# A change to a kernel

A Trainium2 kernel in Tile. Each change is traced through the code before it is run; then its result is given, and at the end why.

## The inputs

The reference program's inputs, by name, type and shape:

~~~text
x: float32 [16, 1024, 256]
adj: int32 [16, 1024, 1024]
L0_gnn_W: float32 [256, 256]
L0_gnn_a: float32 [4, 128]
L1_gnn_W: float32 [256, 256]
L1_gnn_a_src: float32 [4, 64]
L1_gnn_a_dst: float32 [4, 64]
L2_gnn_W: float32 [4, 256, 64]
L2_gnn_a_src: float32 [4, 5, 64]
L2_gnn_a_dst: float32 [4, 5, 64]
L2_gnn_bias: float32 [4, 64]
L2_gnn_ln_gamma: float32 [4, 64]
L2_gnn_ln_beta: float32 [4, 64]
L3_gnn_W: float32 [256, 256]
L3_gnn_a: float32 [1, 512]
~~~

## The kernel

This version passes the check below. Parts that the changes do not touch are left out, as marked.

~~~python
import math
from contextlib import ExitStack
import concourse.bass as bass
import concourse.tile as tile
from concourse import mybir
from concourse.masks import make_identity
from concourse._compat import with_exitstack
F32 = mybir.dt.float32
BF16 = mybir.dt.bfloat16
I32 = mybir.dt.int32
I16 = mybir.dt.int16
FP8 = mybir.dt.float8e4
# ... lines 13 to 16 left out
AX = mybir.AxisListType
P = 128
# ... lines 19 to 40 left out
):
    nc = tc.nc
    B, N, F = x.shape
    H, T, HO = a_src_2.shape
    NB = N // P
# ... lines 46 to 49 left out
    HEADS = (H, H, H, 1)
    NSRC = (H, H, T * H, 1)
    VW = F + T * H
    const = ctx.enter_context(tc.tile_pool(name="const", bufs=1))
    state = ctx.enter_context(tc.tile_pool(name="state", bufs=1))
    work = ctx.enter_context(tc.tile_pool(name="work", bufs=3))
    small = ctx.enter_context(tc.tile_pool(name="small", bufs=4))
    ps_t = ctx.enter_context(tc.tile_pool(name="ps_t", bufs=2, space=bass.MemoryType.PSUM))
    ps_o = ctx.enter_context(tc.tile_pool(name="ps_o", bufs=2, space=bass.MemoryType.PSUM))
    ps_m = ctx.enter_context(tc.tile_pool(name="ps_m", bufs=2, space=bass.MemoryType.PSUM))
    ident = const.tile([P, P], F32, name="ident")
    make_identity(nc, ident)
    neg_half = const.tile([P, H], F32, name="neg_half")
# ... lines 63 to 69 left out
        nc.sync.dma_start(t, bass.AP(tensor=src.tensor, offset=src.offset + offset, ap=[[0, P]] + dims))
        return t
    wa, wd = [], []
    for layer in range(4):
        wa.append(const.tile([P, KC, F + NSRC[layer]], F32, name=f"wa{layer}"))
        wd.append(const.tile([P, KC, NSRC[layer]], F32, name=f"wd{layer}"))
# ... lines 76 to 82 left out
    with tc.tile_pool(name="prep", bufs=3) as prep:
# ... lines 84 to 115 left out
    hT = state.tile([P, KC, N], F32, name="hT")
    v_all = [state.tile([P, NB, VW], F32, name=f"v{i}") for i in range(2)]
    att = state.tile([P, NB, F], F32, name="att")
# ... lines 119 to 121 left out
        for nb in range(NB):
# ... lines 123 to 127 left out
    def mask(nb: int, op):
        nc.vector.tensor_scalar(neg_m[:, nb, :], adj_c[:, nb, :], 0.0, MASKED, op, ALU.mult)
    def prepare(layer: int, nb: int, xt: bass.AP):
        cols = slice(nb * P, (nb + 1) * P)
        st = small.tile([P, nc.vector.BN_STATS_DIM], F32, name="st")
# ... lines 133 to 135 left out
        rs = small.tile([P, 2], F32, name="rs")
        nc.vector.tensor_scalar_add(rs[:, 0:1], mv[:, 1:2], 1e-5)
        nc.gpsimd.tensor_tensor(rs[:, 1:2], rs[:, 0:1], neg_half[:, 0:1], ALU.pow)
        hn = work.tile([P, F], F32, name="hn")
        nc.vector.tensor_scalar(hn, xt, mv[:, 0:1], rs[:, 1:2], ALU.subtract, ALU.mult)
        ph = ps_m.tile([P, HALF], F32, name="pm")
# ... lines 142 to 144 left out
        width = F + NSRC[layer]
        pv = ps_m.tile([P, HALF], F32, name="pm")
# ... lines 147 to 162 left out
        n, slope = len(heads), SLOPE[layer]
        width = F // HEADS[layer]
# ... lines 165 to 167 left out
        z, m, c1, c2 = (c[:, i, :n] for i in range(4))
# ... lines 169 to 192 left out
        for nb in range(NB):
# ... lines 194 to 201 left out
            po = ps_o.tile([P, HALF], F32, name="po")
            sums = small.tile([P, H], F32, name="sums")
            attend(layer, logits, mx[:, :n], v_all[layer % 2][:, nb, F : F + n], po, heads, sums)
            inv = small.tile([P, H], F32, name="inv")
# ... lines 206 to 212 left out
    def attention_by_type(pool, finish):
        v = v_all[0]
        for h in range(H):
# ... lines 216 to 218 left out
            for nb in range(NB):
# ... lines 220 to 234 left out
                po = ps_o.tile([P, HALF], F32, name="po")
                sums = small.tile([P, H], F32, name="sums")
                attend(2, [lt], mx[:, 0:1], None, po, [h], sums)
                inv = small.tile([P, H], F32, name="inv")
# ... lines 239 to 241 left out
        for nb in range(NB):
# ... lines 243 to 249 left out
    def finish_2(nb: int):
        by_head = lambda ap: ap.rearrange("p (h d) -> p h d", h=H)
        wide = lambda ap: ap.unsqueeze(2).to_broadcast([P, H, HO])
# ... lines 253 to 259 left out
        sq = work.tile([P, F], F32, name="sq")
# ... lines 261 to 269 left out
    def graph(b, nxt):
# ... lines 271 to 279 left out
        for nb in range(NB):
            mask(nb, ALU.is_equal)
        for nb in range(NB):
            prepare(0, nb, x_in[:, nb, :])
        with tc.tile_pool(name="l0", bufs=1) as pool:
# ... lines 285 to 287 left out
        with tc.tile_pool(name="l1", bufs=1) as pool:
            attention(1, pool, finish_1)
        with tc.If(has_types > 0) as cmp:
            with tc.tile_pool(name="l2t", bufs=1) as pool:
                attention_by_type(pool, finish_2)
        with cmp.Else():
            with tc.tile_pool(name="l2", bufs=1) as pool:
                attention(2, pool, finish_2)
        for nb in range(NB):
# ... lines 297 to 299 left out
        def finish_3(nb: int):
            y = work.tile([P, F], F32, name="y")
            nc.gpsimd.tensor_add(y, att[:, nb, :], x_cur[:, nb, :])
            nc.sync.dma_start(out[bass.ds(b, 1), nb * P : (nb + 1) * P, :].rearrange("o p f -> p (o f)"), y)
        with tc.tile_pool(name="l3", bufs=1) as pool:
            attention(3, pool, finish_3)
    load_adj(0)
    load_x(0)
    with tc.For_i(0, B - 1) as b:
        graph(b, b + 1)
    graph(B - 1, None)
# ... lines 311 to 342 stand in the diff
PAIRS = 3
NEAR = 60.0
M_PE = 350.0
M_ACT = 0.0
M_DVE = 300.0
MARGIN = {"PE": M_PE, "ACT": M_ACT, "DVE": M_DVE}
PE_LATE = 210.0
ACT_LATE = 160.0
# ... lines 351 to 356 left out
class Plan:
    def __init__(self):
        self.free = dict.fromkeys(("PE", "ACT", "DVE", "POOL", "SP"), 0.0)
        self.now = 0.0
        self.mode = None
        self.last = None
# ... lines 363 to 366 left out
        self.last = engine
        self.free[engine] = start + busy
        self.now = start + busy + more
        for name in writes:
            self.made[name] = self.now
    def cost(self, engine: str, op: str, a: tuple, k: dict):
# ... lines 373 to 375 left out
        if engine == "PE":
            out, left = a[0], a[1]
            wide = size(left) > 64
            swap = 110.0 if self.mode not in (None, wide) else 0.0
            self.mode = wide
# ... lines 381 to 383 left out
                return swap + 57.0, PE_LATE
            return swap + max(59.0, size(out) * 0.833 + 3.0), PE_LATE
        if op == "dma_start":
            total = math.prod(a[0].shape) * mybir.dt.size(a[0].dtype)
# ... lines 388 to 395 stand in the diff
        if engine == "DVE":
            if op == "reciprocal":
                return 200.0, DVE_LATE
            if op == "bn_stats":
                return 327.0, DVE_LATE
            if op == "scalar_tensor_tensor" and n == 512 and not given:
# ... lines 402 to 412 left out
    def engine(self, eng, name: str):
        plan = self
# ... lines 415 to 456 left out
):
    nc = tc.nc
    ctx.enter_context(tc.manual_schedule())
    plan = Plan()
# ... lines 461 to 463 left out
            (nc.tensor, "PE"),
# ... lines 465 to 470 left out
    G, N, F = x.shape
    H, T, HO = a_src_2.shape
    NB = N // P
    KC = F // P
    QUAD = 4
    NQ2 = NB // 2
    SLOPE = (0.2, 0.2, 0.01, 0.2)
    HEADS = (H, H, H, 1)
    LAYERS = len(HEADS)
    WIDTH = [F // n + 2 for n in HEADS]
    VW = max(n * w for n, w in zip(HEADS, WIDTH))
    MAXN = max(HEADS)
    const = ctx.enter_context(tc.tile_pool(name="const", bufs=1))
    ident = const.tile([P, P], F32, name="ident")
    make_identity(nc, ident)
    neg_half = const.tile([P, NB], F32, name="neg_half")
    nc.vector.memset(neg_half, -0.5)
    ones = const.tile([P, P // 2], F32, name="ones")
    nc.vector.memset(ones, 1.0)
    wide_of = [const.tile([P, 2 * P // 2 + 2 * MAXN], F32, name=f"wide{k}") for k in range(3)]
# ... lines 491 to 497 stand in the diff
    wa = [const.tile([P, KC, HEADS[i], WIDTH[i]], F32, name=f"wa{i}") for i in range(LAYERS)]
    bias_r, gamma_r, beta_r = (const.tile([P, F], F32, name=n) for n in ("bias_r", "gamma_r", "beta_r"))
    graphs = ctx.enter_context(tc.tile_pool(name="graphs", bufs=LIVE))
    units = ctx.enter_context(tc.tile_pool(name="units", bufs=3))
    probs = ctx.enter_context(tc.tile_pool(name="probs", bufs=1))
    work = ctx.enter_context(tc.tile_pool(name="work", bufs=2))
    small = ctx.enter_context(tc.tile_pool(name="small", bufs=4))
    dram = ctx.enter_context(tc.tile_pool(name="dram", bufs=3, space=bass.MemoryType.DRAM))
    ps_r = ctx.enter_context(tc.tile_pool(name="ps_r", bufs=1, space=bass.MemoryType.PSUM))
    ps_o = ctx.enter_context(tc.tile_pool(name="ps_o", bufs=2, space=bass.MemoryType.PSUM))
# ... lines 508 to 519 left out
    def drop(k: int):
        banks[k] = plan.now
# ... lines 522 to 530 left out
    def free_wide():
        return max(1.0, min((t for t in wide_free if t is not None), default=0.0)) if any(t is not None for t in wide_free) else False
    def wide_bank(dt=F32):
        k = wide_free.index(min(t for t in wide_free if t is not None))
        wide_free[k] = None
        return ps_r.tile([P, 4096 // mybir.dt.size(dt)], dt, name=f"r{k}"), k
    def leave_wide(k: int):
        wide_free[k] = plan.now
    sooner = []
    folded = {}
    def weights(layer: int):
        yield "SP", lambda: layers[0][0].g.x is not None and (DELAY * layer + 1.0)
        p, slot = numerators()
# ... lines 544 to 557 left out
        for k in range(KC):
            f = slice(k * P, (k + 1) * P)
            if n > 1:
                of = (
# ... lines 562 to 574 left out
        if n == 1:
            for k in range(KC):
                yield "PE", lambda: free_bank() and max(landed, free_bank())
                pw, at = bank()
# ... lines 579 to 591 left out
    def load(g: "Graph"):
# ... lines 593 to 596 left out
        for c in range(2):
            of = x[g.b].rearrange("(q p c) f -> c p q f", p=P, c=2)[c]
            sp.dma_start(g.x[:, c * NQ2 : (c + 1) * NQ2, :], of)
        g.here = plan.now
        g.edges = graphs.tile([P, NQ2, N], BF16, name="mask")
        near = dram.tile([N, N // 2], BF16, name="near", bufs=2)
        to = near.bitcast(FP8)
# ... lines 604 to 606 left out
        for k in range(0, N, N // 4):
            yield "POOL", None
            pool.dma_start(to[k : k + N // 4, :], adj[g.b, k : k + N // 4, :])
        there = plan.now + FETCH
        for q in range(NQ2):
            yield "SP", lambda: there
            sp.dma_start(g.edges[:, q, :], near[:, q * P : (q + 1) * P], transpose=True)
        g.loaded = plan.now + 3000.0
        add(g.until + 2 * STEPS, looked_over(g), plan.now)
    def looked_over(g: "Graph"):
# ... lines 617 to 638 stand in the diff
        e.hn = []
        for i in range(2):
# ... lines 641 to 647 stand in the diff
        ph, left = bank_for(u)
        ph = ph.rearrange("p (k i n) -> p k i n", k=KC, i=2)
        for i in range(2):
# ... lines 651 to 661 stand in the diff
    def project(e, i: int):
        u = e.u
        width = u.n * (u.w + 2)
        yield "PE", lambda: u.layer in folded and free_for(u) and max(folded[u.layer], free_for(u))
        pv, left = bank_for(u)
        for k in range(KC):
            for c in range(0, P, P // 2):
                at = i * P + c
                pe.matmul(
                    pv[c : c + P // 2, :width],
                    e.hT[:, k, at : at + P // 2],
                    wa[u.layer][:, k, :, :].rearrange("p h e -> p (h e)"),
                    start=(k == 0),
                    stop=(k == KC - 1),
# ... lines 676 to 683 stand in the diff
    def prepare(u: "Unit"):
# ... lines 685 to 720 stand in the diff
                and (len(pairs) < PAIRS or not pairs[-PAIRS].left)
                and max(
                    1.0,
# ... lines 724 to 727 left out
            e = Unit()
# ... lines 729 to 734 left out
        mine = wide_of[turns_of[0] % len(wide_of)]
        turns_of[0] += 1
        diag = mine[:, P:]
        mine = mine[:, :P].rearrange("p (c m) -> p c m", c=2)
# ... lines 739 to 742 left out
        pe.matmul(pm[: P // 2, :P], mine[:, 1, :], ident)
        yield "DVE", None
        top = small.tile([2 * MAXN, 1], F32, name="top", bufs=3)
        dve.tensor_reduce(top[: 2 * n], pm[: 2 * n, :P], AX.X, ALU.max)
        drop(k)
        dve.tensor_scalar(diag[: 2 * n, : 2 * n], ident[: 2 * n, : 2 * n], top[: 2 * n], None, ALU.mult)
        yield "PE", free_bank
        pa, k = bank()
# ... lines 751 to 794 stand in the diff
            yield "PE", free_wide
# ... lines 796 to 807 stand in the diff
        pr, k = bank()
        pe.matmul(pr[: P // 2, :P], mine[:, 0, :], ident)
        yield "DVE", None
        row = small.tile([MAXN * NB, P], F32, name="row", bufs=1)
        dve.tensor_copy(row[: n * NB], pr[: n * NB, :P])
        drop(k)
        yield "SP", None
        line = dram.tile([MAXN * NB, P], F32, name="line")
# ... lines 816 to 822 stand in the diff
                over = units.tile([P, N], F32, name="rows_one", bufs=1)
            sp.dma_start(over, bass.AP(tensor=flat.tensor, offset=flat.offset + h * N, ap=[[0, P], [1, N]]))
            u.row.append((over, plan.now))
        if n == 1:
            add(u.until + LATE, last_layer(u), plan.now)
    def taken(count: int, k: int):
# ... lines 829 to 845 stand in the diff
    def numerators():
        k = p_free.index(room())
        p_free[k] = None
        p_holds[k] = 2
        return probs.tile([P, N], F32, name=f"p{k}"), k
    def leave(k: int, holds: int = 1):
# ... lines 852 to 906 stand in the diff
                key = (u, i, h)
                if any(e[:3] != key and e[:3] not in groups for e in covered[:k]):
                    continue
                if len(opened) >= 2:
# ... lines 911 to 920 stand in the diff
        return ps_o.tile([P, 512], F32, name="po")[:, : QUAD * w].rearrange("p (q e) -> p q e", q=QUAD)
    def gather():
        u, i, h, j, p, slot, _ = covered.pop(reach()[1])
        w = u.w
        if (u, i, h) not in groups:
            groups[u, i, h] = [sums_bank(w + 1), 0, len(opened)]
            opened.append(None)
        g = groups[u, i, h]
        po = g[0]
        at = h * (w + 2)
        for q in range(QUAD):
            for c in range(0, P, P // 2):
# ... lines 933 to 939 stand in the diff
                )
# ... lines 941 to 966 stand in the diff
            by = -(10**6) if u.layer < 2 else at_tile[0] + LATER
            add(by, finish(u, h, att[:, :, :w], att[:, :, w]), plan.now)
    def finish(u: "Unit", h: int, att, total):
        n, w = u.n, u.w
        at = h * (w + 2)
        wide = lambda ap: ap.unsqueeze(2).to_broadcast([P, NB, w])
        row = lambda ap: ap[:, h * w : (h + 1) * w].unsqueeze(1).to_broadcast([P, NB, w])
        xs = u.g.x[:, :, h * w : (h + 1) * w]
        eng, name = (dve, "DVE") if u is main[-1] and h >= H - BY_DVE else (pool, "POOL")
        if u.shared:
            yield "DVE", None
            dve.reciprocal(u.inv[:, h, :], total)
            yield name, None
            eng.tensor_mul(att, att, wide(u.inv[:, h, :]))
        else:
            yield name, None
        if u.layer == 2:
# ... lines 984 to 1006 stand in the diff
        finishing[0] -= 1
        u.finished[h] = plan.now
        if len(u.finished) == n:
            u.spent = True
# ... lines 1011 to 1036 stand in the diff
            plan.now = max(plan.now, there)
            for c in range(0, P, P // 2):
# ... lines 1039 to 1050 stand in the diff
            dve.reciprocal(inv, po[:, w : w + 1])
            y = work.tile([P, F], F32, name="y")
# ... lines 1053 to 1061 stand in the diff
                if j:
                    yield "PE", lambda: there(j)
                for nb in range(half):
                    adds(free[nb][0], nb, j)
            for nb in range(half):
                yield "DVE", room_for_y
                y = result(free[nb][0], nb)
                mine = len(ys) - 1
# ... lines 1070 to 1074 left out
                ys[mine] = plan.now
            first = half
        for nb in range(first, NB):
            for j in range(NB):
                t = nb // half * NB + j
                yield "PE", lambda: there(t) and (j or free_bank()) and max(there(t), 0.0 if j else free_bank()), begun + int((nb * NB + j) * PACE) + LATE_SUMS
                if j == 0:
# ... lines 1082 to 1099 stand in the diff
        g.here, g.x = 0.0, None
        g.b, g.loaded, g.done, g.left = b, False, False, NB
        layers.append([])
        for layer in range(LAYERS):
            u = Unit()
# ... lines 1105 to 1110 stand in the diff
    main = []
    fresh, live, third = list(layers), [], -3
    while fresh or live:
        t = len(main)
# ... lines 1115 to 1128 left out
        main.append(pick[2][pick[0]])
        pick[:2] = [pick[0] + 1, t]
        live = [e for e in live if e[0] < 3]
    if G > 5:
        b = G - 4
        order = [(b, 2), (b + 1, 1), (b + 2, 0), (b + 3, 0), (b + 1, 2), (b + 2, 1), (b + 3, 1), (b + 2, 2), (b + 3, 2)]
# ... lines 1135 to 1140 stand in the diff
        begins.append((turn[b, 0] - EARLY, load(us[0].g), us[0].g.until))
        for k, u in enumerate(us):
            u.past = us[k - 1] if k else None
            if u.n > 1:
                at = turn[b, k] // STEPS
                u.turn = at
                u.held = main[at - 3] if at >= 3 else None
# ... lines 1148 to 1154 stand in the diff
                    u.gate = len(main) * STEPS - HOLD
                u.until = turn[b, 2] + 2 * STEPS + STEPS // 2
                begins.append((turn[b, 2] + STEPS // 2, prepare(u), u.until))
    for layer in range(LAYERS):
        begins.append((-(10**6), weights(layer), turn[0, min(layer, 2)] + (layer > 2) * STEPS - 5 * STEPS // 4))
    begins.sort(key=lambda e: e[0])
    jobs = []
    def add(until, gen, ready, first=None):
        jobs.append([until, ready, *(first or next(gen))[:2], gen])
    tiles = [(u, h, j) for u in main for h in range(H) for j in range(NB)]
    while True:
        while begins and (begins[0][0] <= at_tile[0] or not jobs):
            _, gen, until = begins.pop(0)
            add(until, gen, 0.0)
# ... lines 1169 to 1200 stand in the diff
        for job in jobs:
            ready = job[3] is None or job[3]()
# ... lines 1203 to 1210 stand in the diff
            break
        best = {}
        for e in ("SP", "POOL", "DVE", "ACT", "PE"):
            mine = [c for c in can if c[2] == e]
            if mine:
                first = min(c[0] for c in mine)
# ... lines 1217 to 1250 stand in the diff
    nc.vector.tensor_tensor(bad[:, 2:3], bad[:, 0:1], bad[:, 1:2], ALU.max)
    pb = ps_p.tile([P, 512], F32, name="pp0")
    nc.tensor.transpose(pb[0:1, :P], bad[:, 2:3], ident)
    nc.vector.tensor_reduce(bad[0:1, 3:4], pb[0:1, :P], AX.X, ALU.max)
    nc.vector.tensor_copy(wrong, bad[0:1, 3:4])
# ... lines 1256 to 1272 left out
def build(shapes):
    import concourse.bacc as bacc
    nc = bacc.Bacc("TRN2", target_bir_lowering=False, num_devices=1)
    args = [
        nc.dram_tensor(f"in_{n}_dram", s, mybir.dt.from_np(t), kind="ExternalInput").ap() for n, s, t in shapes
    ]
    args.append(nc.dram_tensor("out_0_dram", shapes[0][1], F32, kind="ExternalOutput").ap())
# ... lines 1280 to 1289 left out
~~~

## The check

Each version is built for the chip and then run in the instruction-level simulator with its race detector on. The run must end, and the outputs must be finite and agree with the reference within bounds. A version can fail by a data race, a semaphore race, a deadlock, NaN or inf, wrong values, a read of memory that it has not written, or a refusal by the build. The simulator fills memory that was never written with NaN and refuses most reads of bytes that still belong to an earlier tile. Tile gives a tile its slot at its first write; tiles of one tag take their slots in the order in which the code first writes them, while other ready work may be reordered; a deadlock over slots is found when the kernel is built.

## Change 1, to the kernel above

~~~diff
--- before.py
+++ after.py
@@ -311,32 +311,26 @@
 LEAST = 2.0**-40
 LIVE = 4
 BANKS = 2
-TILES = 13
+TILES = 12
 LATE_TILES = 5
-LATE = 28
-LATE_SUMS = 64
+LATE = 10
+LATE_SUMS = 30
 SLACK = 36
 FETCH = 15000.0
 BY_DVE = 2
-WHOLES = 0
-SPARE = 4
-LEAD = 4
-LAST = 2
-LOOK = 24
-IDLE = 6000.0
-LANDED = 4000.0
+ROW_LEAD = 5
+STAGGER = 2
+V_ONES = 2
 STORE = 2000.0
-WHOLE_BY = 0
 HOLD = 100
-DVE_MORE = 1e9
 DIRECT = 1
 FOLD = 25000.0
 DELAY = 12000.0
 EARLY = 110
 LOADED = 8
-ROWS = 3
+ROWS = 1
 ATTS = 3
-MANY = 2
+MANY = 4
 PACE = 0.0
 AHEAD = 60
 TURNS = 2
@@ -388,8 +382,10 @@
             return (600.0 if engine == "POOL" else 400.0), 2200.0 + total / 180.0
         given = sum(size(v) == 1 for v in aps)
         if engine == "ACT":
+            if "accum_out" in k:
+                return 188.0 + 0.833 * n + 90.0 * (given - 1), ACT_LATE
             if n == 1024:
-                return (1041.0 if "accum_out" in k else (903.0, 1050.0, 1143.0)[given]), ACT_LATE
+                return 952.0, ACT_LATE
             if n <= 64:
                 return 100.0 + 0.7 * n, ACT_LATE
             return 50.0 + 0.833 * n + 114.0 * given + (40.0 if given == 2 else 0.0), ACT_LATE
@@ -491,7 +487,7 @@
     for t in wide_of:
         nc.vector.memset(t, 0.0)
     turns_of = [0]
-    greatest = const.tile([P, 2, G * LAYERS], F32, name="greatest")
+    greatest = const.tile([P, G * LAYERS], F32, name="greatest")
     sums = const.tile([P, G * NB], F32, name="sums")
     def rows(src: bass.AP, offset: int, dims: list):
         return bass.AP(tensor=src.tensor, offset=src.offset + offset, ap=[[0, P]] + dims)
@@ -617,22 +613,15 @@
         e = g.edges.bitcast(FP8)
         for k in range(2 * NQ2):
             yield "ACT", lambda: max(g.loaded, 1.0)
-            seen = work.tile([P, N], BF16, name="seen", bufs=1)
+            seen = work.tile([P, N], FP8, name="seen", bufs=1)
             at = g.b * NB + k
             of = e[:, k // 2, (k % 2) * N : (k % 2 + 1) * N]
-            act.activation(seen, of, AF.Square, bias=-0.5, accum_out=sums[:, at : at + 1])
+            act.activation(seen, of, AF.Square, bias=-0.5, accum_out=sums[:, at : at + 1], saturate=False)
     def mask(g: "Graph", j: int):
         e = g.edges[:, j % NQ2, :].bitcast(FP8)
         return e.rearrange("p (n r c) -> p r n c", r=2, c=2)[:, :, :, j // NQ2]
     def by_blocks(ap: bass.AP):
         return ap.rearrange("p (r n) -> p r n", r=2)
-    EITHER = ("ACT", "DVE")
-    picked = [None]
-    def either_copy(out_ap: bass.AP, in_ap: bass.AP):
-        if picked[0] == "ACT":
-            act.copy(out_ap, in_ap)
-        else:
-            dve.tensor_copy(out_ap, in_ap)
     pairs = []
     def normal(e, rs: bass.AP):
         u = e.u
@@ -641,7 +630,7 @@
             at = nb = 2 * e.pair + i
             e.hn.append(work.tile([P, F], F32, name="hn", bufs=2 * TURNS))
             pool.tensor_scalar(
-                e.hn[-1], u.g.x[:, nb, :], rs[:, 3, at : at + 1], rs[:, 4, at : at + 1], ALU.add, ALU.mult
+                e.hn[-1], u.g.x[:, nb, :], rs[:, 0, at : at + 1], rs[:, 2, at : at + 1], ALU.add, ALU.mult
             )
         e.hT = work.tile([P, KC, 2 * P], F32, name="hT", bufs=PAIRS)
         yield "PE", lambda: free_for(u)
@@ -651,11 +640,8 @@
             for k in range(KC):
                 pe.transpose(ph[:, k, i, :], e.hn[i][:, k * P : (k + 1) * P], ident)
         e.turned = plan.now
-        yield EITHER, None
-        if picked[0] == "ACT":
-            act.activation(e.hT, ph.rearrange("p k i n -> p k (i n)"), AF.Relu)
-        else:
-            dve.tensor_scalar(e.hT, ph.rearrange("p k i n -> p k (i n)"), 0.0, None, ALU.max)
+        yield "ACT", None
+        act.activation(e.hT, ph.rearrange("p k i n -> p k (i n)"), AF.Relu)
         left()
         for i in range(2):
             add(u.until, project(e, i), plan.now)
@@ -676,8 +662,8 @@
                 )
         e.left -= 1
         e.read = plan.now
-        yield EITHER, None
-        either_copy(u.v[:, 2 * e.pair + i, :width], pv[:, :width])
+        yield "ACT", None
+        act.copy(u.v[:, 2 * e.pair + i, :width], pv[:, :width])
         left()
         u.left -= 1
         u.there = plan.now
@@ -685,36 +671,36 @@
         n, w, layer = u.n, u.w, u.layer
         slope = SLOPE[layer]
         width = n * (w + 2)
-        yield "DVE", lambda: (
-            (u.held is None or u.held.spent)
+        yield "ACT", lambda: (
+            (u.held is None or u.held.v_done)
             and u.g.here
             and (u.past is None or len(u.past.finished) == u.past.n)
             and max(u.g.here, *(u.past.finished.values() if u.past else (0.0,)))
         )
         if n > 1 or u.g.b >= G - 2:
-            u.v = units.tile([P, NB, VW], F32, name="v")
+            u.v = u.vals = units.tile([P, NB, VW], F32, name="v")
         else:
-            u.v = units.tile([P, NB, width], F32, name="v_one", bufs=1)
+            u.v = u.vals = units.tile([P, NB, width], F32, name="v_one", bufs=V_ONES)
         v = u.v[:, :, :width].rearrange("p b (h e) -> p b h e", h=n)
         plan.now = max(plan.now, u.g.here)
         xt = u.g.x
-        st = small.tile([P, NB, 2, 3], F32, name="st", bufs=2)
+        st = small.tile([P, 2, NB], F32, name="st", bufs=2)
+        rs = small.tile([P, 3, NB], F32, name="rs", bufs=2)
+        def rows_summed(func, c: int, **k):
+            seen = work.tile([P, 2 * F], BF16, name="seen", bufs=1)
+            act.activation(seen[:, :F], xt[:, i, :], func, accum_out=st[:, c, i : i + 1], **k)
         for i in range(NB):
             if i:
-                yield "DVE", None
-            dve.bn_stats(st[:, i].rearrange("p c s -> p (c s)"), xt[:, i, :])
+                yield "ACT", None
+            rows_summed(AF.Identity, 0)
         yield "POOL", None
-        rs = small.tile([P, 6, NB], F32, name="rs", bufs=2)
-        m0, m1, q0, q1 = st[:, :, 0, 1], st[:, :, 1, 1], st[:, :, 0, 2], st[:, :, 1, 2]
-        pool.tensor_tensor(rs[:, 0, :], m0, m1, ALU.subtract)
-        pool.tensor_tensor(rs[:, 1, :], q0, q1, ALU.add)
-        pool.tensor_tensor(rs[:, 0, :], rs[:, 0, :], rs[:, 0, :], ALU.mult)
-        pool.tensor_tensor(rs[:, 3, :], m0, m1, ALU.add)
-        pool.tensor_scalar(rs[:, 0, :], rs[:, 0, :], 0.25, 1e-5, ALU.mult, ALU.add)
-        pool.tensor_scalar(rs[:, 1, :], rs[:, 1, :], 1.0 / F, 0.0, ALU.mult, ALU.add)
-        pool.tensor_tensor(rs[:, 0, :], rs[:, 0, :], rs[:, 1, :], ALU.add)
-        pool.tensor_tensor(rs[:, 4, :], rs[:, 0, :], neg_half, ALU.pow)
-        pool.tensor_scalar(rs[:, 3, :], rs[:, 3, :], -0.5, 0.0, ALU.mult, ALU.add)
+        pool.tensor_scalar(rs[:, 0, :], st[:, 0, :], -1.0 / F, 0.0, ALU.mult, ALU.add)
+        for i in range(NB):
+            yield "ACT", None
+            rows_summed(AF.Square, 1, bias=rs[:, 0, i : i + 1])
+        yield "POOL", None
+        pool.tensor_scalar(rs[:, 1, :], st[:, 1, :], 1.0 / F, 1e-5, ALU.mult, ALU.add)
+        pool.tensor_tensor(rs[:, 2, :], rs[:, 1, :], neg_half, ALU.pow)
         for pair in range(NB // 2):
             yield "POOL", lambda: (
                 (len(pairs) < TURNS or pairs[-TURNS].turned)
@@ -751,44 +737,34 @@
         for half in range(0, P, P // 2):
             pe.matmul(pa[half : half + P // 2, : 2 * n], ones, diag[:, : 2 * n])
         yield "DVE", None
-        c = small.tile([P, 7, MAXN], F32, name="c", bufs=2)
-        S, D, t, c1, c2, b1, b3 = (c[:, i, :n] for i in range(7))
+        c = small.tile([P, 4, MAXN], F32, name="c", bufs=2)
+        S, D, U, L = (c[:, i, :n] for i in range(4))
         dve.tensor_copy(c[:, 0:2, :n], pa[:, : 2 * n].rearrange("p (c h) -> p c h", c=2))
         drop(k)
         wide = lambda ap: ap.unsqueeze(2).to_broadcast([P, n, NB])
-        arg = small.tile([P, 3, MAXN, NB], F32, name="arg", bufs=3)[:, :, :n, :]
-        if u.shared:
-            dve.tensor_scalar(b1, S, slope - 1.0, None, ALU.mult)
-        else:
-            dve.tensor_add(t, S, D)
-            dve.tensor_scalar(c1, t, 1.0 - slope, 0.0, ALU.mult, ALU.min)
-            dve.scalar_tensor_tensor(b1, S, slope - 1.0, c1, ALU.mult, ALU.add)
-        dve.scalar_tensor_tensor(arg[:, 0], s, 1.0 - slope, wide(b1), ALU.mult, ALU.add)
-        u.fac = small.tile([P, 4, n, NB], F32, name=f"fac{n}", bufs=3)
+        arg = small.tile([P, 5, MAXN, NB], F32, name="arg", bufs=3)[:, :, :n, :]
+        dve.tensor_sub(arg[:, 0], s, wide(S))
+        u.fac = small.tile([P, 2, n, NB], F32, name=f"fac{n}", bufs=3)
         def others():
-            yield "DVE", None
-            if u.shared:
-                dve.tensor_scalar(b3, D, -slope, None, ALU.mult)
-                dve.scalar_tensor_tensor(arg[:, 1], d, 1.0 - slope, wide(b1), ALU.mult, ALU.subtract)
-            else:
-                dve.tensor_scalar(c2, t, slope - 1.0, 0.0, ALU.mult, ALU.min)
-                dve.scalar_tensor_tensor(b3, D, -slope, c2, ALU.mult, ALU.add)
-                dve.tensor_sub(arg[:, 1], d, wide(D))
-            dve.scalar_tensor_tensor(arg[:, 2], d, slope, wide(b3), ALU.mult, ALU.add)
+            yield "POOL", None
+            pool.tensor_add(U, S, D)
+            pool.tensor_add(arg[:, 3], d, wide(S))
+            pool.tensor_scalar(L, U, 0.0, slope - 1.0, ALU.max, ALU.mult)
+            pool.tensor_scalar(U, U, slope, 0.0, ALU.mult, ALU.add)
+            pool.tensor_scalar(arg[:, 1], arg[:, 3], 0.0, slope - 1.0, ALU.max, ALU.mult)
+            pool.tensor_scalar(arg[:, 4], arg[:, 3], slope, 0.0, ALU.mult, ALU.add)
+            pool.tensor_sub(U, U, L)
+            pool.tensor_sub(arg[:, 4], arg[:, 4], arg[:, 1])
+            pool.tensor_sub(arg[:, 2], arg[:, 4], wide(U))
             yield "ACT", None
-            act.activation(u.fac[:, 1:3], arg[:, 1:3], AF.Exp)
+            act.activation(u.fac, arg[:, 1:3], AF.Exp)
+            u.ready = plan.now
             yield "POOL", None
-            if u.shared:
-                add(u.until, flatten(u, v), plan.now)
-            else:
-                pool.memset(v[:, :, :, w], 1.0)
-                pool.tensor_scalar(u.fac[:, 3], u.fac[:, 2], -1.0, 0.0, ALU.mult, ALU.add)
-                u.flat = plan.now
-            u.ready = plan.now
+            add(u.until, flatten(u, v), plan.now)
         add(u.until, others(), plan.now)
         yield "ACT", None
         near_end = mine[:, 0, : n * NB].rearrange("p (h b) -> p h b", h=n)
-        act.activation(near_end, arg[:, 0], AF.Exp)
+        act.activation(near_end, arg[:, 0], AF.Exp, scale=1.0 - slope)
         u.inv = small.tile([P, n, NB], F32, name=f"inv{n}", bufs=3)
         direct = u is main[0] or n == 1 and u.g.b >= G - DIRECT
         if direct:
@@ -796,12 +772,16 @@
             pr, k = wide_bank()
             for b in range(NB):
                 pe.matmul(pr[:, b * P : (b + 1) * P], near_end[:, 0, b : b + 1].to_broadcast([P, P]), ident)
-            yield "DVE", None
-            over = units.tile([P, N], F32, name="rows", bufs=ROWS)
-            dve.tensor_copy(over, pr)
-            leave_wide(k)
-            u.row.append((over, plan.now))
-            if n == 1:
+            if n > 1:
+                u.row.append((None, plan.now))
+                u.across[0] = pr, k, plan.now
+                rowed[0] = u.weighed = 1
+            else:
+                yield "DVE", None
+                over = units.tile([P, N], F32, name="rows", bufs=ROWS)
+                dve.tensor_copy(over, pr)
+                leave_wide(k)
+                u.row.append((over, plan.now))
                 add(u.until + LATE, last_layer(u), plan.now)
                 return
         yield "PE", free_bank
@@ -816,7 +796,7 @@
         sp.dma_start(line[: n * NB], row[: n * NB])
         flat = line[: n * NB]
         for h in range(len(u.row), n):
-            yield "SP", lambda: n == 1 or taken(ROWS, 4 * u.turn + h)
+            yield "SP", lambda: (u.before is None or len(u.before.ps) == u.before.many * NB) if n == 1 else taken(ROWS, 4 * u.turn + h)
             if n > 1:
                 over = units.tile([P, N], F32, name="rows", bufs=ROWS)
             else:
@@ -829,17 +809,25 @@
         k -= count
         return k < 0 or main[k // H].weighed > k % H
     def flatten(u: "Unit", v: bass.AP):
-        flat = u.fac[:, 2].rearrange("p h b -> p b h")
+        to = v
+        if u.layer == 2:
+            yield "POOL", lambda: not flats or (flats[-1].gathered == 2 * H and flats[-1].last)
+            flats.append(u)
+            u.vals = units.tile([P, NB, VW], F32, name="v_flat", bufs=1)
+            to = u.vals.rearrange("p b (h e) -> p b h e", h=u.n)
+        flat = u.fac[:, 1].rearrange("p h b -> p b h")
         for b in range(0, NB, 2):
             yield "POOL", None
-            of = v[:, b : b + 2, :, : u.w]
-            pool.tensor_mul(of, of, flat[:, b : b + 2].unsqueeze(3).to_broadcast([P, 2, u.n, u.w]))
-        pool.tensor_copy(v[:, :, :, u.w], flat)
+            pool.tensor_mul(
+                to[:, b : b + 2, :, : u.w],
+                v[:, b : b + 2, :, : u.w],
+                flat[:, b : b + 2].unsqueeze(3).to_broadcast([P, 2, u.n, u.w]),
+            )
+        pool.tensor_copy(to[:, :, :, u.w], flat)
         u.flat = plan.now
     half_n = N // 2
     p_free = [0.0] * TILES
     p_holds = [0] * TILES
-    weighed = []
     late = [0]
     def room():
         return min((t for t in p_free if t is not None), default=None)
@@ -852,55 +840,49 @@
         p_holds[k] -= holds
         if not p_holds[k]:
             p_free[k] = plan.now
-    def weigh(u: "Unit", h: int, j: int):
+    rowed = [0]
+    flats = []
+    def row_due():
+        if rowed[0] == len(main) * H or rowed[0] * NB - at_tile[0] > ROW_LEAD or not free_wide():
+            return False
+        u, h = main[rowed[0] // H], rowed[0] % H
+        return len(u.row) > h and max(u.row[h][1], free_wide())
+    def spread_row():
+        u, h = main[rowed[0] // H], rowed[0] % H
+        rowed[0] += 1
         r, k = wide_bank()
-        base = -1.0 if u.shared else u.fac[:, 3, h, j : j + 1]
-        act.activation(r, u.row[h][0], AF.Relu, bias=base, scale=u.fac[:, 1, h, j : j + 1])
-        weighed.append((u, None, h, j, r, k, plan.now))
-    def weigh_some(u: "Unit", i: int, j: int):
-        r, at = wide_bank()
-        r = r.rearrange("p (k n) -> p k n", k=MANY)
-        late[0] += 1
-        of = u.row[0][0][:, i * N // MANY : (i + 1) * N // MANY]
-        for k in range(MANY):
-            scale = u.fac[:, 1, 0, j + k : j + k + 1]
-            act.activation(r[:, k], of, AF.Relu, bias=u.fac[:, 3, 0, j + k : j + k + 1], scale=scale)
-        weighed.append((u, i, 0, j, r, at, plan.now))
-    def cover():
-        u, i, h, j, r, at, _ = weighed.pop(0)
+        act.copy(r, u.row[h][0])
+        u.across[h] = r, k, plan.now
+        u.weighed += 1
+    def cover(u: "Unit", h: int, j: int):
+        r, at, _ = u.across[h]
         p, k = numerators()
-        if i is None:
-            base = 1.0 if u.shared else u.fac[:, 2, h, j : j + 1]
-            dve.scalar_tensor_tensor(by_blocks(p), by_blocks(r), base, mask(u.g, j), ALU.add, ALU.mult)
-            covered.extend((u, c, h, j, p[:, c * half_n : (c + 1) * half_n], k, plan.now) for c in range(2))
-        else:
-            p_holds[k] = MANY
-            p = p.rearrange("p (k n) -> p k n", k=MANY)
-            for c in range(MANY):
+        dve.scalar_tensor_tensor(
+            by_blocks(p), by_blocks(r), u.fac[:, 0, h, j : j + 1], mask(u.g, j), ALU.max, ALU.mult
+        )
+        covered.extend((u, c, h, j, p[:, c * half_n : (c + 1) * half_n], k, plan.now) for c in range(2))
+        if j == NB - 1:
+            leave_wide(at)
+    def cover_late(u: "Unit", i: int, j: int, r: bass.AP):
+        p, k = numerators()
+        p_holds[k] = u.many
+        p = p.rearrange("p (k n) -> p k n", k=u.many)
+        for c in range(u.many):
+            if u.many == 2:
                 m = mask(u.g, j + c)[:, i]
-                dve.scalar_tensor_tensor(p[:, c], r[:, c], u.fac[:, 2, h, j + c : j + c + 1], m, ALU.add, ALU.mult)
-                u.ps.append((p[:, c], k, plan.now))
-        leave_wide(at)
+            else:
+                m = mask(u.g, j + c)[:, i // 2, (i % 2) * 256 : (i % 2 + 1) * 256]
+            dve.scalar_tensor_tensor(
+                p[:, c], r, u.fac[:, 0, 0, j + c : j + c + 1], m, ALU.max, ALU.mult
+            )
+            u.ps.append((p[:, c], k, plan.now))
     covered = []
-    def make_whole(u: "Unit", h: int, j: int):
-        p, k = numerators()
-        whole[0] += 1
-        base = -1.0 if u.shared else u.fac[:, 3, h, j : j + 1]
-        act.activation(p, u.row[h][0], AF.Relu, bias=base, scale=u.fac[:, 1, h, j : j + 1])
-        yield "POOL", None
-        pool.tensor_scalar(p, p, 1.0 if u.shared else u.fac[:, 2, h, j : j + 1], 1.0, ALU.add, ALU.mult)
-        yield "POOL", None
-        pool.tensor_mul(by_blocks(p), by_blocks(p), mask(u.g, j))
-        whole[0] -= 1
-        covered.extend((u, c, h, j, p[:, c * half_n : (c + 1) * half_n], k, plan.now) for c in range(2))
-    whole = [0]
-    ahead = set()
     at_tile = [0]
     groups = {}
     opened = []
     def reach():
         best = None
-        for k, (u, i, h, _, _, _, ready) in enumerate(covered):
+        for k, (u, i, h, j, _, _, ready) in enumerate(covered):
             if not hasattr(u, "flat"):
                 continue
             if (u, i, h) not in groups:
@@ -911,10 +893,11 @@
                     if opened[-2] is None:
                         continue
                     ready = max(ready, opened[-2])
-            ready = max(ready, u.flat)
-            if best is None or ready < best[0]:
-                best = ready, k
-        return best
+            ready = max(ready, u.flat, plan.free["PE"])
+            key = ready, turn_of[u], h, j + STAGGER * i
+            if best is None or key < best[0]:
+                best = key, k
+        return best and (best[0][0], best[1])
     def rows_of(ap: bass.AP):
         return ap.rearrange("(q p c) f -> c q p f", p=P, c=2)
     def sums_bank(w: int):
@@ -933,7 +916,7 @@
                 pe.matmul(
                     po[c : c + P // 2, q, :],
                     p[:, q * P + c : q * P + c + P // 2],
-                    u.v[:, j, at : at + w + 1],
+                    u.vals[:, j, at : at + w + 1],
                     start=(g[1] == 0 and q == 0),
                     stop=(g[1] == NB - 1),
                     skip_group_check=True,
@@ -941,26 +924,29 @@
         leave(slot)
         g[1] += 1
         if g[1] == NB:
+            u.gathered, u.last = u.gathered + 1, plan.now
+            u.v_done = u.v_done or u.shared and u.gathered == 2 * H
             add(-(10**6), evacuate(u, i, h, po, g[2]), plan.now)
     finishing = [0]
-    squares = [0, 0.0]
     ys = []
     room_for_y = lambda: len(ys) < 2 or (ys[-2] is not None and max(1.0, ys[-2]))
     taking = {}
     def evacuate(u: "Unit", i: int, h: int, po, turn: int):
         w = u.w
         q = slice(i * QUAD, (i + 1) * QUAD)
-        yield EITHER if u.shared else "DVE", lambda: finishing[0] < ATTS or (u, h) in taking
+        yield "ACT" if u.shared else "DVE", lambda: finishing[0] < ATTS or (u, h) in taking
         if (u, h) not in taking:
             finishing[0] += 1
             taking[u, h] = [work.tile([P, NB, w + 1], F32, name="att", bufs=ATTS), 0]
         att = taking[u, h][0]
         if u.shared:
-            either_copy(att[:, q, :], po)
+            act.copy(att[:, q, :], po)
         else:
             inv = u.inv[:, h, q]
             dve.reciprocal(inv, po[:, :, w])
-            dve.tensor_mul(att[:, q, :w], po[:, :, :w], inv.unsqueeze(2).to_broadcast([P, QUAD, w]))
+            yield "ACT", None
+            for k in range(QUAD):
+                act.activation(att[:, i * QUAD + k, :w], po[:, k, :w], AF.Copy, scale=inv[:, k : k + 1])
         opened[turn] = plan.now
         taking[u, h][1] += 1
         if taking[u, h][1] == 2:
@@ -984,23 +970,28 @@
             eng.tensor_add(att, att, row(bias_r))
             yield "DVE", None
             dve.scalar_tensor_tensor(att, att, 0.0, u.v[:, :, at : at + w], ALU.max, ALU.add)
+            u.added += 1
+            u.v_done = u.added == n
             s = small.tile([P, 4, NB], F32, name="s", bufs=ATTS)
             dve.tensor_reduce(s[:, 0, :], att, AX.X, ALU.add)
-            yield name, lambda: not squares[0] and max(1.0, squares[1])
-            squares[0] += 1
-            eng.tensor_scalar(s[:, 0, :], s[:, 0, :], -1.0 / w, 0.0, ALU.mult, ALU.add)
-            eng.tensor_add(att, att, wide(s[:, 0, :]))
-            sq = work.tile([P, NB, w], F32, name="sq", bufs=1)
-            eng.tensor_mul(sq, att, att)
-            yield "DVE", None
-            dve.tensor_reduce(s[:, 1, :], sq, AX.X, ALU.add)
-            squares[:] = [0, plan.now]
+            yield "POOL", None
+            pool.tensor_scalar(s[:, 0, :], s[:, 0, :], -1.0 / w, 0.0, ALU.mult, ALU.add)
+            for b in range(NB):
+                yield "ACT", None
+                seen = work.tile([P, 2 * F], BF16, name="seen", bufs=1)
+                act.activation(
+                    seen[:, :w], att[:, b, :], AF.Square, bias=s[:, 0, b : b + 1], accum_out=s[:, 1, b : b + 1]
+                )
             yield "POOL", None
             pool.tensor_scalar(s[:, 2, :], s[:, 1, :], 1.0 / w, 1e-6, ALU.mult, ALU.add)
             pool.tensor_tensor(s[:, 3, :], s[:, 2, :], neg_half, ALU.pow)
-            if name != "POOL":
-                yield name, None
-            eng.tensor_mul(att, att, wide(s[:, 3, :]))
+            pool.tensor_mul(s[:, 2, :], s[:, 0, :], s[:, 3, :])
+            for b in range(NB):
+                yield "ACT", None
+                act.activation(
+                    att[:, b, :], att[:, b, :], AF.Identity, bias=s[:, 2, b : b + 1], scale=s[:, 3, b : b + 1]
+                )
+            yield name, None
             eng.tensor_mul(att, att, row(gamma_r))
             eng.tensor_add(att, att, row(beta_r))
         eng.tensor_add(xs, att, xs)
@@ -1011,26 +1002,33 @@
             yield "DVE", None
             at = u.g.b * LAYERS + u.layer
             inv = u.inv.rearrange("p h b -> p (h b)")
-            dve.tensor_reduce(greatest[:, 0, at : at + 1], inv, AX.X, ALU.add)
-            dve.tensor_reduce(greatest[:, 1, at : at + 1], inv, AX.X, ALU.min)
+            dve.tensor_reduce(greatest[:, at : at + 1], inv, AX.X, ALU.add)
     def last_layer(u: "Unit"):
         free = lambda: (
             u.ready
+            and hasattr(u, "flat")
             and at_tile[0] >= u.gate
+            and not row_due()
             and (late[0] < LATE_TILES or (at_tile[0] == len(tiles) and room() is not None and late[0] < TILES - 1))
             and free_wide() and max(u.g.loaded, u.ready, free_wide())
         )
         begun = at_tile[0]
-        for i in range(MANY):
+        part = N // u.many
+        for i in range(u.many):
             if i == 1:
                 add(u.until + LATE_SUMS, last_sums(u), plan.now)
-            for j in range(0, NB, MANY):
+            for j in range(0, NB, u.many):
                 yield "ACT", free, begun + LATE + int((i * NB + j) * SPREAD)
-                weigh_some(u, i, j)
+                late[0] += 1
+                r, at = wide_bank()
+                act.copy(r[:, :part], u.row[0][0][:, i * part : (i + 1) * part])
+                yield "DVE", room, at_tile[0]
+                cover_late(u, i, j, r[:, :part])
+                leave_wide(at)
     def last_sums(u: "Unit"):
         w = u.w
         begun = at_tile[0]
-        half = NB // MANY
+        half = NB // u.many
         def adds(po, nb: int, j: int):
             tile_of, slot, there = u.ps[nb // half * NB + j]
             q = nb % half
@@ -1039,12 +1037,12 @@
                 pe.matmul(
                     po[c : c + P // 2, : w + 1],
                     tile_of[:, q * P + c : q * P + c + P // 2],
-                    u.v[:, j, : w + 1],
+                    u.vals[:, j, : w + 1],
                     start=(j == 0),
                     stop=(j == NB - 1),
                 )
             if q == half - 1:
-                late[0] -= j % MANY == MANY - 1
+                late[0] -= j % u.many == u.many - 1
                 leave(slot)
         def result(po, nb: int):
             inv = u.inv[:, 0, nb : nb + 1]
@@ -1053,9 +1051,10 @@
             ys.append(None)
             dve.scalar_tensor_tensor(y, po[:, :w], inv, u.g.x[:, nb, :], ALU.mult, ALU.add)
             return y
+        last = u is layers[-1][-1]
         there = lambda t: len(u.ps) > t and u.ps[t][2]
         first = 0
-        if u is layers[-1][-1]:
+        if last:
             yield "PE", lambda: there(0) and all(opened) and all(t is not None for t in banks) and max(there(0), *banks, *opened[-2:])
             free = [bank(), bank(), (ps_o.tile([P, 512], F32, name="po"), None), (ps_o.tile([P, 512], F32, name="po"), None)]
             for j in range(NB):
@@ -1082,18 +1081,29 @@
                     po, k = bank()
                 adds(po, nb, j)
             yield "DVE", room_for_y
-            y = result(po, nb)
-            mine = len(ys) - 1
-            drop(k)
+            if last:
+                y = result(po, nb)
+                mine = len(ys) - 1
+                drop(k)
+            else:
+                inv = u.inv[:, 0, nb : nb + 1]
+                dve.reciprocal(inv, po[:, w : w + 1])
+                y = work.tile([P, F], F32, name="y")
+                mine = len(ys)
+                ys.append(None)
+                yield "ACT", None
+                act.activation(y, po[:, :w], AF.Copy, scale=inv)
+                drop(k)
+                yield "POOL", None
+                pool.tensor_add(y, y, u.g.x[:, nb, :])
             made = plan.now + STORE
             yield "SP", lambda: made
             sp.dma_start(rows_of(out[u.g.b])[nb // NQ2, nb % NQ2], y)
             ys[mine] = plan.now
         yield "DVE", None
         at = u.g.b * LAYERS + u.layer
-        dve.tensor_reduce(greatest[:, 0, at : at + 1], u.inv[:, 0, :], AX.X, ALU.add)
-        dve.tensor_reduce(greatest[:, 1, at : at + 1], u.inv[:, 0, :], AX.X, ALU.min)
-        u.spent = u.g.done = True
+        dve.tensor_reduce(greatest[:, at : at + 1], u.inv[:, 0, :], AX.X, ALU.add)
+        u.spent = u.v_done = u.g.done = True
     layers = []
     for b in range(G):
         g = Graph()
@@ -1105,6 +1115,8 @@
             u.g, u.layer, u.n, u.w = g, layer, HEADS[layer], F // HEADS[layer]
             u.finished, u.row, u.weighed, u.spent, u.left = {}, [], 0, False, NB
             u.ps = []
+            u.many = 2 if b == G - 1 else MANY
+            u.across, u.gathered, u.v_done, u.added = {}, 0, False, 0
             u.gate = 0
             u.shared, u.ready = layer < 2, 0.0
             layers[b].append(u)
@@ -1135,6 +1147,7 @@
         main[-9:] = [layers[i][k] for i, k in order]
     STEPS = H * NB
     turn = {(u.g.b, u.layer): k * STEPS for k, u in enumerate(main)}
+    turn_of = {u: k for k, u in enumerate(main)}
     begins = []
     for b, us in enumerate(layers):
         us[0].g.until = turn[b, 0] - LOADED
@@ -1148,7 +1161,8 @@
                 u.until = turn[b, k]
                 begins.append((turn[b, k] - AHEAD, prepare(u), u.until))
             else:
-                u.held = layers[b - 1][k] if b else None
+                u.held = layers[b - V_ONES][k] if b >= V_ONES else None
+                u.before = layers[b - 1][k] if b else None
                 if b >= G - 2:
                     u.held = main[b - G - 1] if len(main) > 2 else None
                 if b == G - 3:
@@ -1169,32 +1183,12 @@
         can = []
         def offer(engine, ready, until, what):
             can.append((max(plan.free[engine], ready), until, engine, what))
-        r_ready = free_wide()
-        while at_tile[0] in ahead:
-            _, _, j = tiles[at_tile[0]]
-            assert j < NB - 1
-            at_tile[0] += 1
-        if at_tile[0] < len(tiles) and r_ready is not False:
+        if row_due():
+            offer("ACT", row_due(), at_tile[0], "row")
+        if at_tile[0] < len(tiles) and room() is not None:
             u, h, j = tiles[at_tile[0]]
-            if len(u.row) > h and u.g.loaded and u.ready:
-                offer("ACT", max(u.row[h][1], u.g.loaded, u.ready, r_ready), at_tile[0] + SLACK, "weigh")
-        if whole[0] < WHOLES and sum(t is not None for t in p_free) > SPARE:
-            k = next(
-                (
-                    k
-                    for k in range(at_tile[0] + LEAD, min(at_tile[0] + LEAD + NB, len(tiles)))
-                    if k not in ahead and tiles[k][2] < NB - LAST
-                ),
-                None,
-            )
-            if k is not None:
-                u, h, j = tiles[k]
-                if len(u.row) > h and u.g.loaded and u.ready:
-                    when = max(u.row[h][1], u.g.loaded, u.ready, room())
-                    if plan.free["POOL"] <= max(plan.free["ACT"], when) + 1000.0 and not any(e[2] == "POOL" for e in jobs if e[3] is None):
-                        offer("ACT", when, at_tile[0] + SLACK - 1, ("whole", k))
-        if weighed and room() is not None:
-            offer("DVE", max(weighed[0][-1], room()), at_tile[0] + SLACK, "cover")
+            if h in u.across and u.g.loaded and u.ready:
+                offer("DVE", max(u.across[h][-1], u.g.loaded, u.ready, room()), at_tile[0] + SLACK, "cover")
         first = reach()
         if first:
             offer("PE", first[0], at_tile[0] + SLACK, "gather")
@@ -1203,8 +1197,6 @@
             if ready:
                 ready = max(job[1], ready)
                 engine = job[2]
-                if engine is EITHER:
-                    engine = "ACT" if max(plan.free["ACT"], ready) <= max(plan.free["DVE"], ready) + DVE_MORE else "DVE"
                 offer(engine, ready, job[0], job)
         if not can:
             assert not jobs and not begins and at_tile[0] == len(tiles), "nothing can go on"
@@ -1217,34 +1209,24 @@
                 best[e] = min((c for c in mine if c[0] <= first + NEAR), key=lambda c: c[1])
         when, _, engine, what = min(best.values(), key=lambda c: c[0])
         plan.now, plan.last = when, None
-        if what == "weigh":
-            u, h, j = tiles[at_tile[0]]
-            weigh(u, h, j)
+        if what == "row":
+            spread_row()
+        elif what == "cover":
+            cover(*tiles[at_tile[0]])
             at_tile[0] += 1
-            if j == NB - 1:
-                u.weighed += 1
-        elif what[0] == "whole":
-            ahead.add(what[1])
-            gen = make_whole(*tiles[what[1]])
-            add(10**6, gen, 0.0)
-            jobs[-1][1] = plan.now
-        elif what == "cover":
-            cover()
         elif what == "gather":
             gather()
         else:
-            picked[0] = engine
             step = next(what[4], None)
             if step is None:
                 jobs.remove(what)
             else:
-                wait = 0.0 if step[0] == engine else MARGIN.get(step[0] if step[0] is not EITHER else "ACT", 40.0) if at_tile[0] < len(tiles) else 40.0
+                wait = 0.0 if step[0] == engine else MARGIN.get(step[0], 40.0) if at_tile[0] < len(tiles) else 40.0
                 what[0] = step[2] if len(step) > 2 else what[0]
                 what[1:4] = [(when if step[0] == engine else plan.now) + wait, *step[:2]]
     bad = small.tile([P, 4], F32, name="bad", bufs=1)
-    nc.vector.tensor_scalar(greatest[:, 0], greatest[:, 0], 1.0 / LEAST, None, ALU.is_le)
-    nc.vector.tensor_scalar(greatest[:, 1], greatest[:, 1], LEAST, None, ALU.is_ge)
-    nc.vector.tensor_reduce(bad[:, 0:1], greatest.rearrange("p c l -> p (c l)"), AX.X, ALU.min)
+    nc.vector.tensor_scalar(greatest, greatest, 1.0 / LEAST, None, ALU.is_le)
+    nc.vector.tensor_reduce(bad[:, 0:1], greatest, AX.X, ALU.min)
     nc.vector.tensor_scalar(bad[:, 0:1], bad[:, 0:1], 1.0, None, ALU.not_equal)
     nc.vector.tensor_scalar(sums, sums, N / 4.0, None, ALU.not_equal)
     nc.vector.tensor_reduce(bad[:, 1:2], sums, AX.X, ALU.max)
~~~

### Trace

1. Hunks in order.
- Constants: `TILES` 13→12, `ROWS` 3→1, `MANY` 2→4; new `ROW_LEAD`, `STAGGER`, `V_ONES`; several removed.
- Cost model: ACT timings only.
- `greatest` loses its middle dimension.
- `seen` becomes FP8 with `saturate=False`; `either_copy` goes.
- `normal`, `prepare`: row statistics move to ACT `accum_out`; `st`, `rs` reshaped.
- `others`, `arg`, `fac`: new factors on POOL, and `flatten` for every layer.
- Direct row: the first row stays in PSUM (`u.across`).
- `flatten`: layer 2 writes a new tile `v_flat`, bufs=1.
- `weigh`, `make_whole` are replaced by `spread_row`, `cover`, `cover_late`.
- `reach`, `gather`, `evacuate`, `finish`, `last_layer`, `last_sums` follow.
- Unit fields, holds, main loop and final test follow.

2. Statistics. `rows_summed(AF.Identity, 0)` writes `st[:, 0, i]` for i = 0..7. POOL makes `rs[:, 0, :]` = -sum/F, the Square passes with that bias write `st[:, 1, i]`, and POOL makes `rs[:, 2, :]` = (sum/F + 1e-5)^-0.5. Does the closure see the right `i`? It is called inside each loop turn. `normal` adds row 0 and multiplies by row 2, so every column is written before its read. The ScalarE activation tables page gives an accumulator output that sums along the free dimension.

3. The tag `seen`, bufs=1. One user writes [P, N] FP8, 1024 bytes; the others [P, 2F] BF16, 1024 bytes if F=256. Each tile has one write and no reader, all on ACT. The FP8 value is (0 or 1 minus 0.5) squared, 0.25, and the sum goes to an F32 column. Whether the builder takes `saturate=False` is not printed; it is an explicit option on a narrow output, and nothing printed speaks against it.

4. Is the new formula the same attention? The row is exp((1-a)(s-S)). `arg[:, 1]` = (a-1)·max(d+S,0), and `arg[:, 2]` = a(d+S) + (1-a)max(d+S,0) - U, with U the same expression at D. For d+S>0, max(row, fac0)·fac1 is proportional to exp(a·d)·max(exp((1-a)(s+d)),1), up to a factor in s alone. For d+S≤0 the threshold is 1, the row is at most 1, and the result is again exp(a·d) scaled. The factor in s cancels in the normalisation. S and D being maxima, no exponent is positive, so no overflow.

5. POOL order inside `others`: `U` becomes S+D, `L` is taken from it, then `U` is scaled and reduced by `L`; `arg[:, 3]` precedes 1 and 4, and 2 comes last. Do the GPSIMD cores need ordering? Each operation stays on its own partitions, and core k owns the same partitions in each instruction. The operands were copied to SBUF by `dve.tensor_copy(c[:, 0:2, :n], ...)`. The definitions of `s` and `d` are left out; the old DVE code read the same names. If they are views of `v`, `flatten` still comes after both reads.

6. `flatten`. For layers 0, 1 and 3 it scales `v` in place and writes column w. Layer 2 needs the unscaled `u.v` later, in `dve.scalar_tensor_tensor(att, att, 0.0, u.v[:, :, at : at + w], ...)`, so it writes `v_flat`. `gather` reads `u.vals[:, j, at : at + w + 1]`, exactly columns 0..w of each head, all written. Can the single slot block? The next layer-2 unit passes only when `flats[-1].gathered == 2 * H and flats[-1].last`, which is after the last matmul reading it was issued. The earlier unit's tiles are earlier in `tiles`, so its covers and gathers do not need the later one.

7. Rows with ROWS=1, H=4 (from `4 * u.turn + h`). For main[0], head 0 goes direct: `rowed[0] = u.weighed = 1`, and `u.across[0]` holds the PSUM tile. Head 1: `taken(1, 1)` tests main[0].weighed > 0, true. Head 2 waits for weighed > 1, set by `spread_row` after ACT reads row 1. A middle row, head 0 of unit 5: k = 19 tests main[4].weighed > 3. The one slot is thus always read before its next DMA. The last graph's layer 3 also uses `rows`, but its `prepare` needs its layer 2 finished, the last unit of `main`.

8. Wide banks. `cover` reads `r` for j = 0..7 and calls `leave_wide(at)` at j = NB-1. Each cover has one PSUM tensor, an SBUF scalar and an SBUF mask, which the VectorE rule allows. Can `last_layer` hold a bank forever while it waits on `room`? Until all main tiles are covered it stops at `late[0] < LATE_TILES`, 5 of 12 number slots; afterwards the condition tests `room()` and `late[0] < TILES - 1`; the others free as PE gathers. `room` may return 0.0, which is falsy, for a never-used slot, but `numerators` picks the smallest value first, so 12 early calls clear all zeros long before layer 3.

9. `last_layer` with many=4: part = 256, i = 0..3, j = 0 and 4. Entries are appended in order i·8 + j + c, and `adds` indexes nb // 2 · 8 + j; nb = 7, j = 7 gives 31, the last of 32. The mask `[:, i // 2, (i % 2) * 256 : ...]` picks the same columns. `leave(slot)` is called four times per slot against `p_holds[k] = u.many`. The last graph uses many = 2, so half = 4 matches its list of four banks. `rows_one` waits for `len(u.before.ps) == u.before.many * NB`, when all copies from it have been issued.

10. `evacuate` for layer 2: reciprocals on DVE, then four ACT copies with `scale=inv[:, k : k + 1]`, before `opened[turn] = plan.now`. Column w of `att` stays unwritten there; does `finish` read it? Only under `if u.shared`, so no.

11. `finish`: `s[:, 1, b]` is filled for eight b before POOL reads it; `s[:, 2, :]` is first the variance, read by the pow, then overwritten with -mean·rstd. The Identity pass gives (att - mean)·rstd, the previous result. The removed `squares` wait guarded `sq`, which is also gone.

12. `v` slots: three in `v`, `held = main[at - 3]`. `v_done` for shared layers comes with the last gather; for layer 2 after all `added` reads. `v_one` has two, held by `layers[b - V_ONES]`, set at the end of `last_sums`. `y` is entered in `ys` before its first write, and `room_for_y` keeps two.

13. Space, taking N=1024 and F=256: `v_one` +8256 and `v_flat` +8448, against two rows -8192, one p tile -4096, `sq` -2048, `seen` -1024: +1344 bytes, plus small `arg` growth less `fac`. The total cannot be formed from the printed lines.

14. Final test: every `greatest` column is written once, by the last `finish` of a unit or by `last_sums`, then reduced over the 2-D tile. No remaining printed use of `EITHER`, `weighed`, `whole` or `squares` as a list survives.

15. No fault follows from the printed lines. The riskiest access is the single `v_flat` slot, closed by the `flats[-1].gathered == 2 * H` wait. What remains is a possible order-dependent slot deadlock for `st`, `c` or `rs`, or a build refusal over space. The forecast is a pass.

Verdict before the run: it passes the check (chance of passing: 77 in 100).

### Result

The version deadlocked.

~~~text
DeadlockException: Deadlock detected!
Tile rs_5469 (needed by I-5611, InstTensorScalarPtr from kernel.py::415) is waiting for a slot of tag 'rs' (without tag= or offset=, a tile's tag is its name) of pool 'small' (bufs=2); all of that tag's slots are held by rs_5284, rs_5510.
If the tiles on a line above must be live at the same time, raise bufs= for their tag or give some of them another tag.
  line 1269, in kernel: nc = build([(n, a.shape, a.dtype) for n, a in arrays.items()])
  line 1262, in build: with tile.TileContext(nc) as tc:
~~~

## Trying a fix

The message says that the first write of `rs_5469`, I-5611, waits while `rs_5284` and `rs_5510` hold both slots of `rs`. In `prepare`, POOL writes `rs` first, and `normal` reads it on POOL for the last of four pairs. Any `rs_5284` reads still behind I-5611 in the POOL queue can never run, so its slot never frees. The change set this off: eight ACT `Square` passes now separate the first `rs` write from the rest, lengthening its life, and preparations interleave; `rs_5510` was even written before `rs_5469`. `held` allows three main units, and a `v_one` unit may run beside them. A repair can supply slots for those overlapping lives; delaying a preparation would alter the plan. `st` now spans both ACT rounds, and `c` now waits for POOL, so they get slots too.

~~~diff
--- before.py
+++ after.py
@@ -685,6 +685,6 @@
         plan.now = max(plan.now, u.g.here)
         xt = u.g.x
-        st = small.tile([P, 2, NB], F32, name="st", bufs=2)
-        rs = small.tile([P, 3, NB], F32, name="rs", bufs=2)
+        st = small.tile([P, 2, NB], F32, name="st", bufs=4)
+        rs = small.tile([P, 3, NB], F32, name="rs", bufs=4)
         def rows_summed(func, c: int, **k):
             seen = work.tile([P, 2 * F], BF16, name="seen", bufs=1)
@@ -738,5 +738,5 @@
             pe.matmul(pa[half : half + P // 2, : 2 * n], ones, diag[:, : 2 * n])
         yield "DVE", None
-        c = small.tile([P, 4, MAXN], F32, name="c", bufs=2)
+        c = small.tile([P, 4, MAXN], F32, name="c", bufs=3)
         S, D, U, L = (c[:, i, :n] for i in range(4))
         dve.tensor_copy(c[:, 0:2, :n], pa[:, : 2 * n].rearrange("p (c h) -> p c h", c=2))
~~~

Four `rs` slots cover three main preparations and one of layer 3, so I-5611 need not wait for reads behind it. With NB=8, four `st` and four `rs` take 640 bytes per partition before padding, against 768 in the passing kernel; three `c` take 192 against 224 if MAXN is 4. The emitted order does not change. The remaining risk is another tag's deadlock, the unknown space total, or a race that the first fault hid. Chance of passing: 72 in 100.

The patched version passed the check.

The run confirms that the shortage was the fault: the build now orders every instruction and the simulated check passes, though the patched version was not run on a chip. It cures the fault for the check without adding a wait, for 384 bytes per partition more than the failed version, before padding and with NB=8 and MAXN=4. The extra slots of `st` and `c` were not run alone, so their need is not proven. "Four `rs` slots cover three main preparations and one of layer 3" counts one layer-3 unit, but `V_ONES = 2` lets `held` admit two.

## Why change 1 failed

A tile's slot stays taken from its first write to its last use, so every preparation between those two points takes one, and an in-order queue cannot run later reads to free it. Before the change one POOL step wrote every row of `rs` that is used, with no ACT round inside, and the start waited for `u.held.spent`; `v_done` and `V_ONES` loosen that. No printed condition counts live `rs` tiles, so four slots settle this built order only.

On a chip. The build stops while the instructions are being ordered, so no program exists and nothing reaches a chip.

The trace in hindsight. Step 2 followed the bytes of `st` and `rs` but not their slots, and step 12 counted only `v`, `v_one` and `y`. Step 15 then named "a possible order-dependent slot deadlock for `st`, `c` or `rs`" and left it without a test, while forecasting a pass.

The test was at hand. The `pairs` limits count pairs across all units, not `rs` tiles, and `held = main[at - 3]` lets three main units be under way, with layer-3 units beside them, against two slots. That shows the risk; the exact overlap comes from the planner.

Step 13's 1344 bytes recounts correctly. It leaves out that `st` and `rs` shrink by 128 and 96 bytes a slot, which is room for more slots: the patched version's four of each take less than the passing kernel's two of each did.

To carry over. When a change stretches a tile's life across more yields of interleaved generators, or lets those generators start sooner, count how many can hold that tag at once against `bufs`, and look for a wait that bounds the number. Under `manual_schedule`, a count above `bufs` is a deadlock where the uses that would free a slot depend on the waiting write, or stand behind it in a queue or depend on work that does; without such a cycle the write only waits.
